# A change to a kernel

A Trainium2 kernel in raw Bass for eight cores. Each change is traced through the code before it is run; then its result is given, and at the end why.

## The inputs

From the reference program:

~~~python
kernel_name = 'mk_seq_preln_d1_jaxref_1024_203db6'
def setup_inputs(seed: int = 0):
    np.random.seed(seed)
    _w = jnp.asarray
    def _L0_attn_setup():
        import jax, jax.numpy as jnp
        import numpy as np
        from math import sqrt
        DIM = 1024
        RANK = 64
        B, T = (4, 4096)
        def _xavier(key, shape):
            fan_in, fan_out = (shape[1], shape[0])
            limit = sqrt(6.0 / (fan_in + fan_out))
            return jax.random.uniform(key, shape, jnp.float32, -limit, limit)
        key = jax.random.key(seed)
        kx, kq, kk, kv = jax.random.split(key, 4)
        return {'x': jax.random.normal(kx, (B, T, DIM), jnp.float32), 'Q': _xavier(kq, (RANK, DIM)), 'K': _xavier(kk, (RANK, DIM)), 'VO': _xavier(kv, (DIM, DIM))}
    _L0_attn_in = _L0_attn_setup()
    def _L0_ffn_setup():
        import jax, jax.numpy as jnp
        import numpy as np
        EPS = 1e-08
        key = jax.random.key(seed)
        kx, kw = jax.random.split(key)
        x = jax.random.normal(kx, (8, 4096, 1024), dtype=jnp.float32)
        weight = jax.random.normal(kw, (1024, 1024), dtype=jnp.float32) * (1.0 / np.sqrt(1024))
        return {'x': x, 'weight': weight}
    _L0_ffn_in = _L0_ffn_setup()
    _d = {
        "L0_attn_x": _L0_attn_in["x"],
        "L0_attn_Q": _L0_attn_in["Q"],
        "L0_attn_K": _L0_attn_in["K"],
        "L0_attn_VO": _L0_attn_in["VO"],
        "L0_ffn_weight": _L0_ffn_in["weight"],
    }
    _x0 = _d["L0_attn_x"]
    _d["L0_attn_x"] = jax.random.normal(jax.random.fold_in(jax.random.key(seed), 1), (4, 4096, 1024), dtype=_x0.dtype)
    del _x0
    return _d
~~~

## The kernel

This version passes the check below. Parts that the changes do not touch are left out, as marked.

~~~python
import numpy as np
import concourse.bass as bass
import concourse.mybir as mybir
from concourse.bass_utils import run_bass_kernel_spmd
from contextlib import ExitStack
F32 = mybir.dt.float32
BF16 = mybir.dt.bfloat16
AX = mybir.AxisListType.X
AF = mybir.ActivationFunctionType
OP = mybir.AluOpType
D = 1024
R = 64
DC = 8
NT = 32
NQ = 16
NG = 8
NB = 4
MAGIC = 12582912.0
S1_EARLY = [(t, j) for j in range(NG) for t in range(4)]
S1_LEAD = [(t, j) for t in range(4, 8) for j in range(NG)]
S1_LATE = [(t, j) for t in range(8, NQ) for j in range(NG)]
S1_ALL = S1_EARLY + S1_LEAD + S1_LATE
S1_BANK = [(2, 3, 6, 7)[s % 4] for s in range(len(S1_EARLY))]
S1_BANK += [4 + s % 4 for s in range(len(S1_LEAD))] + [5 + s % 3 for s in range(len(S1_LATE))]
S1_END = {}
for s, (t, j) in enumerate(S1_ALL):
    S1_END[t // 4] = s + 1
S1_LAG = 6
def s1_bank_free(s):
    return max([u + 1 for u in range(s) if S1_BANK[u] == S1_BANK[s]], default=0)
S1_STEPS = [[] for _ in range(NT + 1)]
for s, (t, j) in enumerate(S1_EARLY):
    S1_STEPS[min(4 * j + 5 + t, NT)].append(s)
def kq_evicted(g):
    return 0 if g < 0 else g + 1 + min(g + 1, NB)
def share(n_items, first, last, slot):
    if not first <= slot <= last:
        return range(0)
    k, n = slot - first, last - first + 1
    return range(n_items * k // n, n_items * (k + 1) // n)
def st_share(n, slot):
    return share(NT, 16, 31, slot) if n == 0 else share(NT, 2, 31, slot)
VO_SLOT = {(t // 4 + 1) * 32 + 8 * (t % 4) + 1: t for t in range(NQ - 4)}
RS_SLOT = {k + 3: t for k, t in VO_SLOT.items()}
AT_SLOT = {k + 7: t for k, t in VO_SLOT.items()}
FF_SLOT = {k + 11: t for k, t in VO_SLOT.items()}
LAST = 32 * NB
WABS_SLOT = {8 + j // 2: (j - 1, j) for j in range(1, DC, 2)}
WTOT_SLOT = 12
WQ_SLOT = {16 + 2 * j: j for j in range(DC)}
TL = NQ - 4
TAIL = [("T", 11), ("V", 12), ("F", 11), ("V", 13), ("V", 14), ("V", 15), ("T", 12), ("F", 12), ("T", 13), ("F", 13),
        ("T", 14), ("F", 14), ("T", 15), ("F", 15)]
PAIRS = [(k, "V", t, 4) for k, t in VO_SLOT.items()] + [(k, "F", t, 4) for k, t in FF_SLOT.items() if k < LAST]
PAIRS = [x[1:] for x in sorted(PAIRS)]
PAIRS += [("V", 12, 2), ("F", 11, 4), ("V", 13, 0), ("V", 14, 4), ("V", 15, 0), ("F", 12, 2), ("F", 13, 4),
          ("F", 14, 2), ("F", 15, 0)]
PAIR_OF = {(kind, t): b for kind, t, b in PAIRS}
def pair_before(kind, t):
    at = [x[:2] for x in PAIRS].index((kind, t))
    same = [x[:2] for x in PAIRS[:at] if x[2] == PAIRS[at][2]]
    return same[-1] if same else None
def build_nc():
    nc = bass.Bass("TRN2", target_bir_lowering=False, dynamic_dma_scratch_size=4096)
    xb = nc.dram_tensor("xb", [128 * NT, D], F32, kind="ExternalInput").ap()
    kq = nc.dram_tensor("kq", [128, DC * 128], F32, kind="ExternalInput").ap()
    vo = nc.dram_tensor("vo", [D, D], F32, kind="ExternalInput").ap()
    wt = nc.dram_tensor("wt", [D, D], F32, kind="ExternalInput").ap()
    y = nc.dram_tensor("y", [128 * NQ, D], F32, kind="ExternalOutput").ap()
    es = ExitStack()
    with es:
        def sb(name, shape, dt=F32):
            return es.enter_context(nc.sbuf_tensor(name, shape, dt))
        def sem(name):
            return es.enter_context(nc.semaphore(name))
        xn = sb("xn", [128, NT * 1024], BF16)
        PT = [sb("PT0", [128, NT * 512], BF16), sb("PT1", [128, NT * 512], BF16)]
        VOc = sb("VOc", [128, DC * 1024], BF16)
        wq = sb("wq", [128, DC * 1024], BF16)
        xkT = sb("xkT", [66, NT * 128], BF16)
        xqT = sb("xqT", [66, NQ * 128], BF16)
        OT = [sb(f"OT{p}", [128, DC * 512], BF16) for p in range(2)]
        hx = [sb(f"hx{p}", [128, D]) for p in range(2)]
        hn = sb("hn", [128, D])
        aq = [sb(f"aq{p}", [128, D], BF16) for p in range(2)]
        aqT = sb("aqT", [128, D], BF16)
        KQT = sb("KQT", [128, DC * 128], BF16)
        ident = sb("ident", [128, 128], BF16)
        ones32 = sb("ones32", [128, 32], BF16)
        onesf = sb("onesf", [128, 128])
# ... lines 91 to 96 left out
        nmr = sb("nmr", [128, NT])
        pmax = sb("pmax", [128, NQ * NG])
        nm = sb("nm", [128, NQ])
        HL = sb("HL", [128, 2 * NQ], BF16)
        ssum = sb("ssum", [128, 512])
        rinv = sb("rinv", [128, NQ])
        asum8 = sb("asum8", [128, 8])
# ... lines 104 to 106 left out
        PT1f = PT[1][:].bitcast(F32)
        xs = [PT1f[:, 1024 * p:1024 * (p + 1)] for p in range(8)]
        xnT = [PT[0][:, 8192 + 4096 * p:8192 + 4096 * (p + 1)] for p in range(2)]
        PT0f = PT[0][:].bitcast(F32)
        hxt = [PT0f[:, 1024 * r:1024 * (r + 1)] for r in range(4)]
        hnt = [PT0f[:, 1024 * r:1024 * (r + 1)] for r in range(4, 8)]
        aTt = [OT[0][:, 1024 * r:1024 * (r + 1)] for r in range(4)]
        def hx_of(t):
            return hx[t % 2][:] if t < TL else hxt[t - TL]
        def aT_of(t):
            return aqT[:] if t < TL else aTt[t - TL]
        pb = [es.enter_context(nc.psum_tensor(f"pb{k}", [128, 512], F32)) for k in range(8)]
# ... lines 119 to 122 left out
        d_r = [sem(f"d_r{p}") for p in range(2)]
        d_o = [sem(f"d_o{p}") for p in range(2)]
        d_t = [sem(f"d_t{r}") for r in range(4)]
        a_hn, v_sc, g_round, a_aq = sem("a_hn"), sem("v_sc"), sem("g_round"), sem("a_aq")
        g_init, g_scaled, g_clip, g_xn = sem("g_init"), sem("g_scaled"), sem("g_clip"), sem("g_xn")
        v_seq = sem("v_seq")
        v_mv, v_nmr, v_s1 = sem("v_mv"), sem("v_nmr"), sem("v_s1")
        a_ln, a_rstd, a_xn, a_xT, a_kq = sem("a_ln"), sem("a_rstd"), sem("a_xn"), sem("a_xT"), sem("a_kq")
        t_xT, t_kq, t_s1 = sem("t_xT"), sem("t_kq"), sem("t_s1")
        v_HL, t_rows, v_rows = sem("v_HL"), sem("t_rows"), sem("v_rows")
        t_st, a_exp, t_pv, a_ot = sem("t_st"), sem("a_exp"), sem("t_pv"), sem("a_ot")
        t_sum, v_ss, t_sr, v_rinv = sem("t_sum"), sem("v_ss"), sem("t_sr"), sem("v_rinv")
        a_wabs, v_wsum, t_wtot, v_ws, a_wq = (sem("a_wabs"), sem("v_wsum"), sem("t_wtot"), sem("v_ws"),
                                              sem("a_wq"))
# ... lines 137 to 148 left out
            def load(t):
                if t >= 2:
                    e.wait_ge(d_o[t % 2], 16 * (t // 2))
                e.dma_start(out=hx[t % 2][:], in_=xb[128 * t:128 * (t + 1), :]).then_inc(d_r[t % 2], 16)
# ... lines 153 to 167 left out
        def _(e):
# ... lines 169 to 181 left out
            for i in range(1, NT, 2):
                e.wait_ge(d_x[i % 8], 16 * (i // 8 + 1))
                e.wait_ge(a_rstd, i // 2 + 1)
                e.tensor_scalar(out=xn[:, 1024 * i:1024 * (i + 1)], in0=xs[i % 8], scalar1=mv[:, 2 * i:2 * i + 1],
                                scalar2=rstd[:, i:i + 1], op0=OP.subtract, op1=OP.mult).then_inc(g_xn, 1)
            e.dma_start(out=VOc[:].rearrange("p (c f) -> p c f", f=1024),
                        in_=vo.rearrange("(c p) f -> p c f", p=128)).then_inc(d_vo, 16)
            e.wait_ge(v_ws, 1)
            for j in range(DC):
                e.tensor_scalar(out=xs[j], in0=xs[j], scalar1=wst[:, 2:3], scalar2=MAGIC,
                                op0=OP.mult, op1=OP.add).then_inc(g_scaled, 1)
                e.wait_ge(g_scaled, j + 1)
                e.tensor_scalar(out=xs[j], in0=xs[j], scalar1=MAGIC + 1.0, scalar2=MAGIC - 1.0,
# ... lines 195 to 201 left out
        def _(e):
            done = [0]
            def own(inst):
                done[0] += 1
                inst.then_inc(v_seq, 1)
            def settle():
                e.wait_ge(v_seq, done[0])
            def half_stats(i, eh):
                p = 12 * (i % 2) + 6 * eh
                own(e.bn_stats(out=st6[:, p:p + 6], in_=xs[i % 8][:, 512 * eh:512 * eh + 512]))
                return done[0]
            def aggregate(i, after):
                p = 12 * (i % 2)
                e.wait_ge(v_seq, after)
                e.bn_aggr(out=mv[:, 2 * i:2 * i + 2], in_=st6[:, p:p + 12]).then_inc(v_mv, 1)
            def shift(k):
                c = slice(2 * k, 2 * k + 2)
                e.wait_ge(a_rstd, k + 1)
                e.scalar_tensor_tensor(out=nmr[:, c], in0=mv[:, 4 * k:4 * k + 4].rearrange("p (t two) -> p t two", two=2)[:, :, 0],
                                       scalar=-1.0, in1=rstd[:, c], op0=OP.mult, op1=OP.mult).then_inc(v_nmr, 1)
            def s1_max(s):
                t, j = S1_ALL[s]
                e.wait_ge(t_s1, s + 1)
                e.reduce_max(out=pmax[:, NG * t + j:NG * t + j + 1], in_=pb[S1_BANK[s]][:], axis=AX).then_inc(v_s1, 1)
            def negmax(n):
                e.wait_ge(v_s1, S1_END[n])
                own(e.tensor_reduce(out=nm[:, 4 * n:4 * n + 4],
                                    in_=pmax[:, 4 * NG * n:4 * NG * (n + 1)].rearrange("p (t j) -> p t j", j=NG),
                                    axis=AX, op=OP.max, negate=True))
                hl = HL[:, 8 * n:8 * n + 8].rearrange("p (t two) -> p t two", two=2)
                settle()
                own(e.tensor_copy(out=hl[:, :, 0], in_=nm[:, 4 * n:4 * n + 4]))
                settle()
                e.tensor_tensor(out=hl[:, :, 1], in0=nm[:, 4 * n:4 * n + 4], in1=hl[:, :, 0],
                                op=OP.subtract).then_inc(v_HL, 1)
            def rows(n):
                e.wait_ge(t_rows, n + 1)
                e.tensor_copy(out=xqT[64:66, 512 * n:512 * n + 512], in_=pb[7][64:66, :]).then_inc(v_rows, 1)
            both = 0
            for i in range(NT):
                e.wait_ge(d_x[i % 8], 16 * (i // 8 + 1))
# ... lines 243 to 250 left out
                if i >= S1_LAG:
                    for s in S1_STEPS[i - S1_LAG]:
                        s1_max(s)
            aggregate(NT - 1, both)
            shift(NT // 2 - 1)
            for now in S1_STEPS[NT - S1_LAG:]:
                for s in now:
                    s1_max(s)
            negmax(0)
            rows(0)
            def weight_scale():
                e.wait_ge(a_wabs, DC)
                e.reduce_sum(out=wst[:, 0:1], in_=asum8[:], axis=AX).then_inc(v_wsum, 1)
                e.wait_ge(t_wtot, 1)
                own(e.tensor_scalar(out=wst[:, 1:2], in0=pb[4][:, 0:1], scalar1=1.0 / (D * D), scalar2=1e-8,
                                    op0=OP.mult, op1=OP.add))
                settle()
                own(e.reciprocal(out=wst[:, 2:3], in_=wst[:, 1:2]))
                e.tensor_scalar_mul(out=wst[:, 3:4], in0=wst[:, 1:2], scalar1=1.0 / 127.0).then_inc(v_ws, 1)
                settle()
            def row_sums(n):
                e.wait_ge(t_sum, n + 1)
                e.tensor_copy(out=ssum[:], in_=pb[7][:]).then_inc(v_ss, 1)
            def row_inv(n):
                e.wait_ge(t_sr, n + 1)
                e.reciprocal(out=rinv[:, 4 * n:4 * n + 4], in_=pb[7][:, 0:4]).then_inc(v_rinv, 1)
            def chain(t):
                p = t % 2
# ... lines 279 to 346 left out
            def out_rows(t):
                h = hx_of(t)
                b = PAIR_OF["F", t]
                e.wait_ge(t_f, t + 1)
                for eh in range(2):
                    c = slice(512 * eh, 512 * eh + 512)
                    e.scalar_tensor_tensor(out=h[:, c], in0=pb[b + eh][:], scalar=tst[:, 8 * t + 7:8 * t + 8],
                                           in1=h[:, c], op0=OP.mult, op1=OP.add).then_inc(v_out, 1)
            for kb in range(NT):
                s1_max(S1_END[0] + kb)
            negmax(1)
            rows(1)
            for n in range(NB):
                for slot in range(8 if n == 0 else 0, 32):
                    k = 32 * n + slot
                    if n == 0:
                        for s in share(2 * NT, 10, 28, slot):
                            s1_max(S1_END[1] + s)
                        if slot == 29:
                            negmax(2)
                            negmax(3)
                        if slot == 31:
                            row_sums(0)
                    if k == WTOT_SLOT:
                        weight_scale()
                    if n >= 1 and slot == 0:
                        row_inv(n - 1)
                    if 1 <= n < 3 and slot == 1:
                        rows(n + 1)
                    if n >= 1 and slot == 4:
                        row_sums(n)
                    if k in VO_SLOT:
# ... lines 379 to 398 left out
        def _(e):
            def rstd_of(k):
                c = slice(2 * k, 2 * k + 2)
                e.wait_ge(v_mv, 2 * k + 2)
                e.activation(out=lnv[:, c], in_=mv[:, 4 * k:4 * k + 4].rearrange("p (t two) -> p t two", two=2)[:, :, 1],
                             func=AF.Ln, bias=eps[:, 0:1]).then_inc(a_ln, 1)
                e.wait_ge(a_ln, k + 1)
                e.activation(out=rstd[:, c], in_=lnv[:, c], func=AF.Exp, scale=-0.5).then_inc(a_rstd, 1)
            def normalise(i):
                e.wait_ge(v_nmr, i // 2 + 1)
                e.activation(out=xn[:, 1024 * i:1024 * (i + 1)], in_=xs[i % 8], func=AF.Identity,
                             bias=nmr[:, i:i + 1], scale=rstd[:, i:i + 1]).then_inc(a_xn, 1)
            def evict_xT(i):
                g, r = divmod(i, 4)
                e.wait_ge(t_xT, i + 1)
                if g >= 2:
                    e.wait_ge(t_kq, g - 1)
                e.copy(out=xnT[g % 2].rearrange("p (c f) -> p c f", f=512)[:, :, 128 * r:128 * r + 128],
                       in_=pbh[4 + i % 2].rearrange("p (c f) -> p c f", f=128)).then_inc(a_xT, 1)
            def evict_kq(g):
                e.wait_ge(t_kq, g + 1)
                e.copy(out=xkT[0:64, 512 * g:512 * g + 512], in_=pb[g % 2][0:64, :]).then_inc(a_kq, 1)
                if g < NB:
                    e.mul(out=xqT[0:64, 512 * g:512 * g + 512], in_=pb[g % 2][64:128, :],
                          mul=1.0 / 32.0).then_inc(a_kq, 1)
            e.wait_ge(g_init, 8)
            rstd_of(0)
            for i in range(NT):
                if i % 2 == 0 and i + 2 < NT:
# ... lines 428 to 431 left out
                    evict_xT(i - 1)
                if i >= 5 and i % 4 == 1:
                    evict_kq(i // 4 - 1)
            evict_xT(NT - 1)
            evict_kq(NG - 1)
            def exps(n, kb):
                e.wait_ge(t_st, NT * n + kb + 1)
                if n == 1 and kb % 4 == 0:
                    e.wait_ge(a_wq, kb // 4 + 1)
                if n >= 2 and kb == 0:
                    e.wait_ge(t_pv, DC * (n - 1))
                    e.wait_ge(t_sum, n - 1)
                e.activation(out=PT[n % 2][:, 512 * kb:512 * kb + 512], in_=pb[2 + kb % 2][:],
                             func=AF.Exp).then_inc(a_exp, 1)
            def evict_ot(n, c):
                e.wait_ge(t_pv, DC * n + c + 1)
                if n >= 2 and c == 0:
                    e.wait_ge(t_vo, 4 * (n - 1))
                e.copy(out=OT[n % 2][:, 512 * c:512 * c + 512], in_=pb[c % 2][:]).then_inc(a_ot, 1)
            def weight_abs(j):
                e.wait_ge(d_w[j], 16)
                if j:
                    e.wait_ge(a_wabs, j)
                e.activation(out=hn[:], in_=xs[j], func=AF.Abs, accum_out=asum8[:, j:j + 1]).then_inc(a_wabs, 1)
            def weight_quant(j):
                e.wait_ge(g_clip, j + 1)
                e.activation(out=wq[:, 1024 * j:1024 * (j + 1)], in_=xs[j], func=AF.Copy, bias=-MAGIC).then_inc(a_wq, 1)
            def rstd2(t):
                s = tst[:, 8 * t:8 * t + 8]
                e.wait_ge(v_mv2, t + 1)
                e.activation(out=s[:, 3:4], in_=s[:, 1:2], func=AF.Ln, bias=eps[:, 0:1]).then_inc(a_ln2, 1)
                e.wait_ge(a_ln2, t + 1)
                e.activation(out=s[:, 3:4], in_=s[:, 3:4], func=AF.Exp, scale=-0.5).then_inc(a_rstd2, 1)
            def evict_aT(t):
                e.wait_ge(t_aT, t + 1)
                if t < TL:
                    if t:
                        e.wait_ge(t_f, t)
                else:
                    e.wait_ge(t_vo, TL)
                e.copy(out=aT_of(t), in_=pbh[6]).then_inc(a_aT, 1)
            def rounded(t):
                e.wait_ge(g_round, t - TL + 1)
                e.wait_ge(t_aT, t - 1)
                e.activation(out=aq[t % 2][:], in_=hnt[t - TL], func=AF.Copy, bias=-MAGIC).then_inc(a_aq, 1)
            def centre(t):
                e.wait_ge(v_mv2, t + 1)
                e.activation(out=hnt[t - TL], in_=hxt[t - TL], func=AF.Identity, bias=tst[:, 8 * t:8 * t + 1],
                             scale=-1.0).then_inc(a_hn, 1)
            for kb in range(NT):
                exps(0, kb)
            evict_ot(0, 0)
            evict_ot(0, 1)
            for n in range(NB):
                for slot in range(8 if n == 0 else 0, 32):
                    k = 32 * n + slot
                    if slot % 4 == 3:
                        evict_ot(n, slot // 4)
                    if k in WQ_SLOT:
                        weight_quant(WQ_SLOT[k])
# ... lines 492 to 519 left out
        def _(e):
            def xpose(i):
                e.wait_ge((a_xn, g_xn)[i % 2], i // 2 + 1)
                if i >= 2:
                    e.wait_ge(a_xT, i - 1)
                for j in range(DC):
                    last = e.transpose(pbh[4 + i % 2][:, 128 * j:128 * j + 128],
                                       xn[:, 1024 * i + 128 * j:1024 * i + 128 * j + 128], ident[:])
                last.then_inc(t_xT, 1)
            def project(g):
                e.wait_ge(a_xT, 4 * g + 4)
                if g >= 2:
                    e.wait_ge(a_kq, kq_evicted(g - 2))
                for c in range(DC):
                    last = e.matmul(pb[g % 2][:], KQT[:, 128 * c:128 * c + 128], xnT[g % 2][:, 512 * c:512 * c + 512],
                                    start=(c == 0), stop=(c == DC - 1))
                last.then_inc(t_kq, 1)
            def s1(s):
                t, j = S1_ALL[s]
                e.wait_ge(a_kq, kq_evicted(max(t // 4, j)))
                if s1_bank_free(s):
                    e.wait_ge(v_s1, s1_bank_free(s))
                e.matmul(pb[S1_BANK[s]][:], xqT[0:66, 128 * t:128 * t + 128], xkT[0:66, 512 * j:512 * j + 512],
                         start=True, stop=True).then_inc(t_s1, 1)
            def rows(n):
                e.wait_ge(v_HL, n + 1)
                if n >= 2:
                    e.wait_ge(v_rinv, n - 1)
                for r in range(4):
                    t = 4 * n + r
                    last = e.matmul(pb[7][64:66, 128 * r:128 * r + 128], HL[:, 2 * t:2 * t + 2], ident[:],
                                    start=True, stop=True)
                last.then_inc(t_rows, 1)
            def st(n, kb):
                e.wait_ge(v_rows, n + 1)
                if NT * n + kb >= 2:
                    e.wait_ge(a_exp, NT * n + kb - 1)
                else:
                    e.wait_ge(v_s1, max(u + 1 for u in range(len(S1_EARLY)) if S1_BANK[u] == 2 + kb))
                e.matmul(pb[2 + kb % 2][:], xkT[0:66, 128 * kb:128 * kb + 128], xqT[0:66, 512 * n:512 * n + 512],
                         start=True, stop=True).then_inc(t_st, 1)
            def pv(n, c, kb):
                if kb == 0 and DC * n + c >= 2:
                    e.wait_ge(a_ot, DC * n + c - 1)
                if c < 1:
                    e.wait_ge(a_exp, NT * n + kb + 1)
                last = e.matmul(pb[c % 2][:], xn[:, 1024 * kb + 128 * c:1024 * kb + 128 * c + 128],
                                PT[n % 2][:, 512 * kb:512 * kb + 512], start=(kb == 0), stop=(kb == NT - 1))
                if kb == NT - 1:
                    last.then_inc(t_pv, 1)
            def sums(n):
                if n == 0:
                    e.wait_ge(v_s1, len(S1_ALL))
                elif n < 3:
                    e.wait_ge(v_rows, n + 2)
                else:
                    e.wait_ge(v_rinv, n)
                for r in range(8):
                    for q in range(4):
                        last = e.matmul(pb[7][32 * q:32 * q + 32, :], ones32[:],
                                        PT[n % 2][:, 512 * (4 * r + q):512 * (4 * r + q) + 512],
                                        start=(r == 0), stop=(r == 7))
                last.then_inc(t_sum, 1)
            def sum_rows(n):
                e.wait_ge(v_ss, n + 1)
                for r in range(4):
                    last = e.matmul(pb[7][:, r:r + 1], ssum[:, 128 * r:128 * r + 128], sel[:], start=True, stop=True)
                last.then_inc(t_sr, 1)
            def pair_free(kind, t):
                prev = pair_before(kind, t)
                if prev is None:
                    e.wait_ge(v_ws, 1)
                elif prev[0] == "V":
                    e.wait_ge(v_hop, 2 * prev[1] + 2)
                else:
                    e.wait_ge(v_out, 2 * prev[1] + 2)
            def proj_out(t):
# ... lines 597 to 599 left out
                if t == 0:
                    e.wait_ge(d_vo, 16)
                for c in range(DC):
                    e.wait_ge(a_ot, DC * n + c + 1)
                    for eh in range(2):
                        last = e.matmul(pb[b + eh][:], OT[n % 2][:, 512 * c + 128 * r:512 * c + 128 * r + 128],
                                        VOc[:, 1024 * c + 512 * eh:1024 * c + 512 * eh + 512],
                                        start=(c == 0), stop=(c == DC - 1))
                last.then_inc(t_vo, 1)
            def apose(t):
                if t < TL:
                    e.wait_ge(v_aq, t + 1)
                else:
                    e.wait_ge(a_aq, t - TL + 1)
                if t:
                    e.wait_ge(a_aT, t)
                for j in range(DC):
                    last = e.transpose(pbh[6][:, 128 * j:128 * j + 128], aq[t % 2][:, 128 * j:128 * j + 128], ident[:])
                last.then_inc(t_aT, 1)
            def ffn(t):
                b = PAIR_OF["F", t]
                e.wait_ge(a_aT, t + 1)
                if t == 0:
                    e.wait_ge(a_wq, DC)
                pair_free("F", t)
                for j in range(DC):
                    for oh in range(2):
                        last = e.matmul(pb[b + oh][:], aT_of(t)[:, 128 * j:128 * j + 128],
                                        wq[:, 1024 * j + 512 * oh:1024 * j + 512 * oh + 512],
                                        start=(j == 0), stop=(j == DC - 1))
                last.then_inc(t_f, 1)
# ... lines 631 to 635 left out
                    project(i // 4 - 1)
                for s in S1_STEPS[i]:
                    s1(s)
            project(NG - 1)
            for s in S1_STEPS[NT]:
                s1(s)
            rows(0)
            st(0, 0)
            st(0, 1)
            for kb in range(NT):
                pv(0, 0, kb)
                pv(0, 1, kb)
                if kb + 2 < NT:
                    st(0, kb + 2)
                s1(S1_END[0] + kb)
            for n in range(NB):
                for slot in range(8 if n == 0 else 0, 32):
                    k = 32 * n + slot
                    now = share(2 * NT, 10, 28, slot) if n == 0 else range(0)
                    for kb in range(8):
                        pv(n, slot // 4, 8 * (slot % 4) + kb)
                        if kb % 2 == 1 and kb // 2 < len(now):
                            s1(S1_END[1] + now[kb // 2])
                    if n == 0:
                        if slot == 9:
                            rows(1)
                            e.wait_ge(v_rows, 2)
                        if slot == 31:
                            sums(0)
                    if k == WTOT_SLOT:
                        e.wait_ge(v_wsum, 1)
                        e.matmul(pb[4][:, 0:1], onesf[:], wst[:, 0:1], start=True, stop=True).then_inc(t_wtot, 1)
                    if n >= 1 and slot == 0:
                        sum_rows(n - 1)
                    if 1 <= n < 3 and slot == 1:
                        rows(n + 1)
                    if n >= 1 and slot == 4:
                        sums(n)
                    if n + 1 < NB:
# ... lines 675 to 691 left out
_NC_CACHE = {}
def get_nc():
    if "nc" not in _NC_CACHE:
        _NC_CACHE["nc"] = build_nc()
    return _NC_CACHE["nc"]
# ... lines 697 to 719 left out
~~~

## The check

Each version is built for the chip and then run in the instruction-level simulator with its race detector on. The run must end, and the outputs must be finite and agree with the reference within bounds. A version can fail by a data race, a semaphore race, a deadlock, NaN or inf, wrong values, a read of memory that it has not written, or a refusal by the build. The simulator fills memory that was never written with NaN and refuses most reads of bytes that still belong to an earlier tile. The race detector takes semaphore waits and drains, with what follows from them, as order. Queue order serves between TensorE's matmuls and transposes, except in the row-tile case below; on another engine it does not order a compute instruction's write after an earlier compute instruction's read, whatever the distance. It also counts as data races, when nothing orders them, two engines on one PSUM bank and 32-partition quadrant, reads included; two matmuls from different row tiles of one tiling mode into one bank and quadrant; and two Pool instructions in which different Q7 cores both read or both write the same 16 partitions, the cores being counted from each operand's start partition. A wait on an engine's compute instruction covers its earlier compute instructions. Most reads of SBUF or PSUM bytes last written under another tensor's name are refused, padding included.

## Change 1, to the kernel above

~~~diff
--- before.py
+++ after.py
@@ -17,20 +17,26 @@
 NB = 4
 MAGIC = 12582912.0
 S1_EARLY = [(t, j) for j in range(NG) for t in range(4)]
-S1_LEAD = [(t, j) for t in range(4, 8) for j in range(NG)]
-S1_LATE = [(t, j) for t in range(8, NQ) for j in range(NG)]
-S1_ALL = S1_EARLY + S1_LEAD + S1_LATE
-S1_BANK = [(2, 3, 6, 7)[s % 4] for s in range(len(S1_EARLY))]
-S1_BANK += [4 + s % 4 for s in range(len(S1_LEAD))] + [5 + s % 3 for s in range(len(S1_LATE))]
+S1_LATE = [(t, j) for t in range(4, NQ) for j in range(NG)]
+S1_ALL = S1_EARLY + S1_LATE
+S1_LEAD = 20
+S1_BANK = [(2, 3, 6, 7)[s % 4] for s in range(12)] + [6 + s % 2 for s in range(20)]
+S1_BANK += [(4, 6, 7)[s % 3] for s in range(S1_LEAD)] + [5 + s % 3 for s in range(64 - S1_LEAD)] + [7] * 32
 S1_END = {}
 for s, (t, j) in enumerate(S1_ALL):
     S1_END[t // 4] = s + 1
-S1_LAG = 6
+S1_LAG = 5
+SPLIT = 12
+ROWS_STEP = 17
+ST_STEP = {18 + kb // 3: range(3 * (kb // 3), 3 * (kb // 3) + 3) for kb in range(SPLIT)}
+PV_STEP = {20 + r: range(3 * r, 3 * r + 3) for r in range(4)}
+PV_STEP.update({24 + r: range(12 + 8 * r, 20 + 8 * r) for r in range(8)})
+PV_REST = 76
 def s1_bank_free(s):
     return max([u + 1 for u in range(s) if S1_BANK[u] == S1_BANK[s]], default=0)
 S1_STEPS = [[] for _ in range(NT + 1)]
 for s, (t, j) in enumerate(S1_EARLY):
-    S1_STEPS[min(4 * j + 5 + t, NT)].append(s)
+    S1_STEPS[min(4 * j + 5 + (t // 2 if j < 3 else t), NT)].append(s)
 def kq_evicted(g):
     return 0 if g < 0 else g + 1 + min(g + 1, NB)
 def share(n_items, first, last, slot):
@@ -38,8 +44,17 @@
         return range(0)
     k, n = slot - first, last - first + 1
     return range(n_items * k // n, n_items * (k + 1) // n)
+def s1_share(n, slot):
+    if n == 0 and slot < 12:
+        return [len(S1_EARLY) + S1_LEAD + 3 * (slot - 8) + k for k in range(3)]
+    if n == 0:
+        return [len(S1_EARLY) + 32 + k for k in share(32, 12, 29, slot)]
+    late = [5, 6, 7, 8, 13, 14, 15, 16, 21, 22, 23, 24, 29, 30, 31]
+    if n == 1 and slot in late:
+        return [len(S1_EARLY) + 64 + k for k in share(32, 0, len(late) - 1, late.index(slot))]
+    return []
 def st_share(n, slot):
-    return share(NT, 16, 31, slot) if n == 0 else share(NT, 2, 31, slot)
+    return share(NT, 17, 31, slot) if n == 0 else share(NT, 2, 31, slot)
 VO_SLOT = {(t // 4 + 1) * 32 + 8 * (t % 4) + 1: t for t in range(NQ - 4)}
 RS_SLOT = {k + 3: t for k, t in VO_SLOT.items()}
 AT_SLOT = {k + 7: t for k, t in VO_SLOT.items()}
@@ -47,7 +62,7 @@
 LAST = 32 * NB
 WABS_SLOT = {8 + j // 2: (j - 1, j) for j in range(1, DC, 2)}
 WTOT_SLOT = 12
-WQ_SLOT = {16 + 2 * j: j for j in range(DC)}
+WQ_SLOT = {17 + 2 * j: j for j in range(DC)}
 TL = NQ - 4
 TAIL = [("T", 11), ("V", 12), ("F", 11), ("V", 13), ("V", 14), ("V", 15), ("T", 12), ("F", 12), ("T", 13), ("F", 13),
         ("T", 14), ("F", 14), ("T", 15), ("F", 15)]
@@ -97,6 +112,9 @@
         nmr = sb("nmr", [128, NT])
         pmax = sb("pmax", [128, NQ * NG])
         nm = sb("nm", [128, NQ])
+        nm1 = sb("nm1", [128, 4])
+        fdif = sb("fdif", [128, 4])
+        fexp = sb("fexp", [128, 4])
         HL = sb("HL", [128, 2 * NQ], BF16)
         ssum = sb("ssum", [128, 512])
         rinv = sb("rinv", [128, NQ])
@@ -107,6 +125,8 @@
         PT1f = PT[1][:].bitcast(F32)
         xs = [PT1f[:, 1024 * p:1024 * (p + 1)] for p in range(8)]
         xnT = [PT[0][:, 8192 + 4096 * p:8192 + 4096 * (p + 1)] for p in range(2)]
+        O1 = [wq[:].bitcast(F32)[:, 512 * c:512 * (c + 1)] for c in range(DC)]
+        factor = hn[:, 0:512]
         PT0f = PT[0][:].bitcast(F32)
         hxt = [PT0f[:, 1024 * r:1024 * (r + 1)] for r in range(4)]
         hnt = [PT0f[:, 1024 * r:1024 * (r + 1)] for r in range(4, 8)]
@@ -123,6 +143,8 @@
         d_r = [sem(f"d_r{p}") for p in range(2)]
         d_o = [sem(f"d_o{p}") for p in range(2)]
         d_t = [sem(f"d_t{r}") for r in range(4)]
+        t_o1, a_o1, g_o1, v_ot, v_fd, a_fx, v_D, t_F, a_F = (sem("t_o1"), sem("a_o1"), sem("g_o1"), sem("v_ot"), sem("v_fd"), sem("a_fx"),
+                                                       sem("v_D"), sem("t_F"), sem("a_F"))
         a_hn, v_sc, g_round, a_aq = sem("a_hn"), sem("v_sc"), sem("g_round"), sem("a_aq")
         g_init, g_scaled, g_clip, g_xn = sem("g_init"), sem("g_scaled"), sem("g_clip"), sem("g_xn")
         v_seq = sem("v_seq")
@@ -186,6 +208,10 @@
                                 scalar2=rstd[:, i:i + 1], op0=OP.subtract, op1=OP.mult).then_inc(g_xn, 1)
             e.dma_start(out=VOc[:].rearrange("p (c f) -> p c f", f=1024),
                         in_=vo.rearrange("(c p) f -> p c f", p=128)).then_inc(d_vo, 16)
+            e.wait_ge(a_F, 1)
+            for c in range(DC):
+                e.wait_ge(a_o1, c + 1)
+                e.tensor_tensor(out=O1[c], in0=O1[c], in1=factor, op=OP.mult).then_inc(g_o1, 1)
             e.wait_ge(v_ws, 1)
             for j in range(DC):
                 e.tensor_scalar(out=xs[j], in0=xs[j], scalar1=wst[:, 2:3], scalar2=MAGIC,
@@ -223,20 +249,38 @@
                 t, j = S1_ALL[s]
                 e.wait_ge(t_s1, s + 1)
                 e.reduce_max(out=pmax[:, NG * t + j:NG * t + j + 1], in_=pb[S1_BANK[s]][:], axis=AX).then_inc(v_s1, 1)
+            def high_low(n, src):
+                hl = HL[:, 8 * n:8 * n + 8].rearrange("p (t two) -> p t two", two=2)
+                settle()
+                own(e.tensor_copy(out=hl[:, :, 0], in_=src))
+                settle()
+                e.tensor_tensor(out=hl[:, :, 1], in0=src, in1=hl[:, :, 0], op=OP.subtract).then_inc(v_HL, 1)
             def negmax(n):
                 e.wait_ge(v_s1, S1_END[n])
                 own(e.tensor_reduce(out=nm[:, 4 * n:4 * n + 4],
                                     in_=pmax[:, 4 * NG * n:4 * NG * (n + 1)].rearrange("p (t j) -> p t j", j=NG),
                                     axis=AX, op=OP.max, negate=True))
-                hl = HL[:, 8 * n:8 * n + 8].rearrange("p (t two) -> p t two", two=2)
-                settle()
-                own(e.tensor_copy(out=hl[:, :, 0], in_=nm[:, 4 * n:4 * n + 4]))
-                settle()
-                e.tensor_tensor(out=hl[:, :, 1], in0=nm[:, 4 * n:4 * n + 4], in1=hl[:, :, 0],
-                                op=OP.subtract).then_inc(v_HL, 1)
-            def rows(n):
-                e.wait_ge(t_rows, n + 1)
-                e.tensor_copy(out=xqT[64:66, 512 * n:512 * n + 512], in_=pb[7][64:66, :]).then_inc(v_rows, 1)
+                high_low(n, nm[:, 4 * n:4 * n + 4])
+            def negmax_first():
+                e.wait_ge(v_s1, SPLIT)
+                own(e.tensor_reduce(out=nm1[:], in_=pmax[:, 0:4 * NG].rearrange("p (t j) -> p t j", j=NG)[:, :, 0:SPLIT // 4],
+                                    axis=AX, op=OP.max, negate=True))
+                high_low(0, nm1[:])
+            def rows(n, nth, bank):
+                e.wait_ge(t_rows, nth)
+                e.tensor_copy(out=xqT[64:66, 512 * n:512 * n + 512], in_=pb[bank][64:66, :]).then_inc(v_rows, 1)
+            def factors():
+                e.tensor_tensor(out=fdif[:], in0=nm[:, 0:4], in1=nm1[:], op=OP.subtract).then_inc(v_fd, 1)
+            def factor_diagonals():
+                e.wait_ge(a_fx, 1)
+                for r in range(4):
+                    e.tensor_scalar(out=ssum[:, 128 * r:128 * r + 128], in0=ident[:], scalar1=fexp[:, r:r + 1],
+                                    scalar2=None, op0=OP.mult).then_inc(v_D, 1)
+            def join(c):
+                e.wait_ge(t_pv, c + 1)
+                e.wait_ge(g_o1, c + 1)
+                e.tensor_tensor(out=OT[0][:, 512 * c:512 * c + 512], in0=pb[c % 2][:], in1=O1[c],
+                                op=OP.add).then_inc(v_ot, 1)
             both = 0
             for i in range(NT):
                 e.wait_ge(d_x[i % 8], 16 * (i // 8 + 1))
@@ -251,13 +295,19 @@
                 if i >= S1_LAG:
                     for s in S1_STEPS[i - S1_LAG]:
                         s1_max(s)
+                        if s == SPLIT - 1:
+                            negmax_first()
+                if i == ROWS_STEP + S1_LAG:
+                    rows(0, 1, 0)
             aggregate(NT - 1, both)
             shift(NT // 2 - 1)
             for now in S1_STEPS[NT - S1_LAG:]:
                 for s in now:
                     s1_max(s)
             negmax(0)
-            rows(0)
+            factors()
+            rows(0, 2, 3)
+            factor_diagonals()
             def weight_scale():
                 e.wait_ge(a_wabs, DC)
                 e.reduce_sum(out=wst[:, 0:1], in_=asum8[:], axis=AX).then_inc(v_wsum, 1)
@@ -270,7 +320,12 @@
                 settle()
             def row_sums(n):
                 e.wait_ge(t_sum, n + 1)
-                e.tensor_copy(out=ssum[:], in_=pb[7][:]).then_inc(v_ss, 1)
+                if n == 0:
+                    own(e.tensor_tensor(out=ssum[:], in0=pb[6][:], in1=factor, op=OP.mult))
+                    settle()
+                    e.tensor_tensor(out=ssum[:], in0=pb[7][:], in1=ssum[:], op=OP.add).then_inc(v_ss, 1)
+                else:
+                    e.tensor_copy(out=ssum[:], in_=pb[7][:]).then_inc(v_ss, 1)
             def row_inv(n):
                 e.wait_ge(t_sr, n + 1)
                 e.reciprocal(out=rinv[:, 4 * n:4 * n + 4], in_=pb[7][:, 0:4]).then_inc(v_rinv, 1)
@@ -352,27 +407,35 @@
                     c = slice(512 * eh, 512 * eh + 512)
                     e.scalar_tensor_tensor(out=h[:, c], in0=pb[b + eh][:], scalar=tst[:, 8 * t + 7:8 * t + 8],
                                            in1=h[:, c], op0=OP.mult, op1=OP.add).then_inc(v_out, 1)
-            for kb in range(NT):
-                s1_max(S1_END[0] + kb)
-            negmax(1)
-            rows(1)
+            for k in range(S1_LEAD):
+                s1_max(len(S1_EARLY) + k)
+            join(0)
+            join(1)
             for n in range(NB):
                 for slot in range(8 if n == 0 else 0, 32):
                     k = 32 * n + slot
+                    if n < 2:
+                        for s in s1_share(n, slot):
+                            s1_max(s)
+                            if s + 1 == S1_END[1]:
+                                negmax(1)
                     if n == 0:
-                        for s in share(2 * NT, 10, 28, slot):
-                            s1_max(S1_END[1] + s)
-                        if slot == 29:
+                        if slot == 13:
+                            rows(1, 3, 4)
+                        if slot % 4 == 3 and slot >= 11:
+                            join(slot // 4)
+                        if slot == 30:
                             negmax(2)
-                            negmax(3)
                         if slot == 31:
                             row_sums(0)
+                    if k == 64:
+                        negmax(3)
                     if k == WTOT_SLOT:
                         weight_scale()
                     if n >= 1 and slot == 0:
                         row_inv(n - 1)
                     if 1 <= n < 3 and slot == 1:
-                        rows(n + 1)
+                        rows(n + 1, n + 3, 7)
                     if n >= 1 and slot == 4:
                         row_sums(n)
                     if k in VO_SLOT:
@@ -417,10 +480,22 @@
                        in_=pbh[4 + i % 2].rearrange("p (c f) -> p c f", f=128)).then_inc(a_xT, 1)
             def evict_kq(g):
                 e.wait_ge(t_kq, g + 1)
-                e.copy(out=xkT[0:64, 512 * g:512 * g + 512], in_=pb[g % 2][0:64, :]).then_inc(a_kq, 1)
+                e.copy(out=xkT[0:64, 512 * g:512 * g + 512], in_=pb[1][0:64, :]).then_inc(a_kq, 1)
                 if g < NB:
-                    e.mul(out=xqT[0:64, 512 * g:512 * g + 512], in_=pb[g % 2][64:128, :],
+                    e.mul(out=xqT[0:64, 512 * g:512 * g + 512], in_=pb[1][64:128, :],
                           mul=1.0 / 32.0).then_inc(a_kq, 1)
+            def exps(n, kb):
+                e.wait_ge(t_st, NT * n + kb + 1)
+                if n == 1 and kb % 4 == 0:
+                    e.wait_ge(a_wq, kb // 4 + 1)
+                if n >= 2 and kb == 0:
+                    e.wait_ge(t_pv, DC * (n - 1))
+                    e.wait_ge(t_sum, n - 1)
+                e.activation(out=PT[n % 2][:, 512 * kb:512 * kb + 512], in_=pb[2 + kb % 2][:],
+                             func=AF.Exp).then_inc(a_exp, 1)
+            def evict_o1(c):
+                e.wait_ge(t_o1, c + 1)
+                e.copy(out=O1[c], in_=pb[0][:]).then_inc(a_o1, 1)
             e.wait_ge(g_init, 8)
             rstd_of(0)
             for i in range(NT):
@@ -432,17 +507,21 @@
                     evict_xT(i - 1)
                 if i >= 5 and i % 4 == 1:
                     evict_kq(i // 4 - 1)
+                for kb in ST_STEP.get(i - 1, []):
+                    exps(0, kb)
+                for u in PV_STEP.get(i - 1, []):
+                    if u % SPLIT == SPLIT - 1:
+                        evict_o1(u // SPLIT)
             evict_xT(NT - 1)
+            for u in PV_STEP[NT - 1]:
+                if u % SPLIT == SPLIT - 1:
+                    evict_o1(u // SPLIT)
             evict_kq(NG - 1)
-            def exps(n, kb):
-                e.wait_ge(t_st, NT * n + kb + 1)
-                if n == 1 and kb % 4 == 0:
-                    e.wait_ge(a_wq, kb // 4 + 1)
-                if n >= 2 and kb == 0:
-                    e.wait_ge(t_pv, DC * (n - 1))
-                    e.wait_ge(t_sum, n - 1)
-                e.activation(out=PT[n % 2][:, 512 * kb:512 * kb + 512], in_=pb[2 + kb % 2][:],
-                             func=AF.Exp).then_inc(a_exp, 1)
+            for u in range(PV_REST, SPLIT * DC):
+                if u % SPLIT == SPLIT - 1:
+                    evict_o1(u // SPLIT)
+            e.wait_ge(v_fd, 1)
+            e.activation(out=fexp[:], in_=fdif[:], func=AF.Exp).then_inc(a_fx, 1)
             def evict_ot(n, c):
                 e.wait_ge(t_pv, DC * n + c + 1)
                 if n >= 2 and c == 0:
@@ -452,9 +531,10 @@
                 e.wait_ge(d_w[j], 16)
                 if j:
                     e.wait_ge(a_wabs, j)
-                e.activation(out=hn[:], in_=xs[j], func=AF.Abs, accum_out=asum8[:, j:j + 1]).then_inc(a_wabs, 1)
+                e.activation(out=aq[0][:], in_=xs[j], func=AF.Abs, accum_out=asum8[:, j:j + 1]).then_inc(a_wabs, 1)
             def weight_quant(j):
                 e.wait_ge(g_clip, j + 1)
+                e.wait_ge(v_ot, j + 1)
                 e.activation(out=wq[:, 1024 * j:1024 * (j + 1)], in_=xs[j], func=AF.Copy, bias=-MAGIC).then_inc(a_wq, 1)
             def rstd2(t):
                 s = tst[:, 8 * t:8 * t + 8]
@@ -478,14 +558,16 @@
                 e.wait_ge(v_mv2, t + 1)
                 e.activation(out=hnt[t - TL], in_=hxt[t - TL], func=AF.Identity, bias=tst[:, 8 * t:8 * t + 1],
                              scale=-1.0).then_inc(a_hn, 1)
-            for kb in range(NT):
+            exps(0, SPLIT)
+            exps(0, SPLIT + 1)
+            e.wait_ge(t_F, 1)
+            e.copy(out=factor, in_=pb[5][:]).then_inc(a_F, 1)
+            for kb in range(SPLIT + 2, NT):
                 exps(0, kb)
-            evict_ot(0, 0)
-            evict_ot(0, 1)
             for n in range(NB):
                 for slot in range(8 if n == 0 else 0, 32):
                     k = 32 * n + slot
-                    if slot % 4 == 3:
+                    if n and slot % 4 == 3:
                         evict_ot(n, slot // 4)
                     if k in WQ_SLOT:
                         weight_quant(WQ_SLOT[k])
@@ -528,10 +610,10 @@
                 last.then_inc(t_xT, 1)
             def project(g):
                 e.wait_ge(a_xT, 4 * g + 4)
-                if g >= 2:
-                    e.wait_ge(a_kq, kq_evicted(g - 2))
+                if g >= 1:
+                    e.wait_ge(a_kq, kq_evicted(g - 1))
                 for c in range(DC):
-                    last = e.matmul(pb[g % 2][:], KQT[:, 128 * c:128 * c + 128], xnT[g % 2][:, 512 * c:512 * c + 512],
+                    last = e.matmul(pb[1][:], KQT[:, 128 * c:128 * c + 128], xnT[g % 2][:, 512 * c:512 * c + 512],
                                     start=(c == 0), stop=(c == DC - 1))
                 last.then_inc(t_kq, 1)
             def s1(s):
@@ -541,44 +623,72 @@
                     e.wait_ge(v_s1, s1_bank_free(s))
                 e.matmul(pb[S1_BANK[s]][:], xqT[0:66, 128 * t:128 * t + 128], xkT[0:66, 512 * j:512 * j + 512],
                          start=True, stop=True).then_inc(t_s1, 1)
-            def rows(n):
-                e.wait_ge(v_HL, n + 1)
-                if n >= 2:
-                    e.wait_ge(v_rinv, n - 1)
+            def rows(n, nth, bank):
+                e.wait_ge(v_HL, nth)
                 for r in range(4):
                     t = 4 * n + r
-                    last = e.matmul(pb[7][64:66, 128 * r:128 * r + 128], HL[:, 2 * t:2 * t + 2], ident[:],
+                    last = e.matmul(pb[bank][64:66, 128 * r:128 * r + 128], HL[:, 2 * t:2 * t + 2], ident[:],
                                     start=True, stop=True)
                 last.then_inc(t_rows, 1)
             def st(n, kb):
-                e.wait_ge(v_rows, n + 1)
+                if n:
+                    e.wait_ge(v_rows, n + 2)
+                else:
+                    e.wait_ge(v_rows, 1 if kb < SPLIT else 2)
                 if NT * n + kb >= 2:
                     e.wait_ge(a_exp, NT * n + kb - 1)
                 else:
-                    e.wait_ge(v_s1, max(u + 1 for u in range(len(S1_EARLY)) if S1_BANK[u] == 2 + kb))
+                    e.wait_ge(v_s1, SPLIT)
                 e.matmul(pb[2 + kb % 2][:], xkT[0:66, 128 * kb:128 * kb + 128], xqT[0:66, 512 * n:512 * n + 512],
                          start=True, stop=True).then_inc(t_st, 1)
+            def pv_first(u):
+                c, kb = divmod(u, SPLIT)
+                if kb == 0 and c:
+                    e.wait_ge(a_o1, c)
+                if c == 0:
+                    e.wait_ge(a_exp, kb + 1)
+                last = e.matmul(pb[0][:], xn[:, 1024 * kb + 128 * c:1024 * kb + 128 * c + 128],
+                                PT[0][:, 512 * kb:512 * kb + 512], start=(kb == 0), stop=(kb == SPLIT - 1))
+                if kb == SPLIT - 1:
+                    last.then_inc(t_o1, 1)
             def pv(n, c, kb):
-                if kb == 0 and DC * n + c >= 2:
-                    e.wait_ge(a_ot, DC * n + c - 1)
+                first = SPLIT if n == 0 else 0
+                if kb == first:
+                    if n == 0:
+                        if c == 0:
+                            e.wait_ge(a_o1, DC)
+                        elif c == 1:
+                            e.wait_ge(a_kq, kq_evicted(NG - 1))
+                        else:
+                            e.wait_ge(v_ot, c - 1)
+                    elif n == 1 and c < 2:
+                        e.wait_ge(v_ot, DC - 1 + c)
+                    else:
+                        e.wait_ge(a_ot, DC * (n - 1) + c - 1)
                 if c < 1:
                     e.wait_ge(a_exp, NT * n + kb + 1)
                 last = e.matmul(pb[c % 2][:], xn[:, 1024 * kb + 128 * c:1024 * kb + 128 * c + 128],
-                                PT[n % 2][:, 512 * kb:512 * kb + 512], start=(kb == 0), stop=(kb == NT - 1))
+                                PT[n % 2][:, 512 * kb:512 * kb + 512], start=(kb == first), stop=(kb == NT - 1))
                 if kb == NT - 1:
                     last.then_inc(t_pv, 1)
             def sums(n):
                 if n == 0:
-                    e.wait_ge(v_s1, len(S1_ALL))
+                    e.wait_ge(v_s1, S1_END[2])
+                    for r in range(SPLIT // 4):
+                        for q in range(4):
+                            e.matmul(pb[6][32 * q:32 * q + 32, :], ones32[:],
+                                     PT[0][:, 512 * (4 * r + q):512 * (4 * r + q) + 512],
+                                     start=(r == 0), stop=(r == SPLIT // 4 - 1))
                 elif n < 3:
-                    e.wait_ge(v_rows, n + 2)
+                    e.wait_ge(v_rows, n + 3)
                 else:
                     e.wait_ge(v_rinv, n)
-                for r in range(8):
+                first = SPLIT // 4 if n == 0 else 0
+                for r in range(first, 8):
                     for q in range(4):
                         last = e.matmul(pb[7][32 * q:32 * q + 32, :], ones32[:],
                                         PT[n % 2][:, 512 * (4 * r + q):512 * (4 * r + q) + 512],
-                                        start=(r == 0), stop=(r == 7))
+                                        start=(r == first), stop=(r == 7))
                 last.then_inc(t_sum, 1)
             def sum_rows(n):
                 e.wait_ge(v_ss, n + 1)
@@ -600,7 +710,10 @@
                 if t == 0:
                     e.wait_ge(d_vo, 16)
                 for c in range(DC):
-                    e.wait_ge(a_ot, DC * n + c + 1)
+                    if n == 0:
+                        e.wait_ge(v_ot, c + 1)
+                    else:
+                        e.wait_ge(a_ot, DC * (n - 1) + c + 1)
                     for eh in range(2):
                         last = e.matmul(pb[b + eh][:], OT[n % 2][:, 512 * c + 128 * r:512 * c + 128 * r + 128],
                                         VOc[:, 1024 * c + 512 * eh:1024 * c + 512 * eh + 512],
@@ -636,30 +749,50 @@
                     project(i // 4 - 1)
                 for s in S1_STEPS[i]:
                     s1(s)
+                if i == ROWS_STEP:
+                    rows(0, 1, 0)
+                for kb in ST_STEP.get(i, []):
+                    st(0, kb)
+                for u in PV_STEP.get(i, []):
+                    pv_first(u)
             project(NG - 1)
+            for u in range(PV_REST, PV_REST + 8):
+                pv_first(u)
             for s in S1_STEPS[NT]:
                 s1(s)
-            rows(0)
-            st(0, 0)
-            st(0, 1)
-            for kb in range(NT):
+            for u in range(PV_REST + 8, SPLIT * DC):
+                pv_first(u)
+            rows(0, 2, 3)
+            st(0, SPLIT)
+            st(0, SPLIT + 1)
+            for kb in range(SPLIT, NT):
                 pv(0, 0, kb)
                 pv(0, 1, kb)
+                if kb == SPLIT + 1:
+                    e.wait_ge(v_D, 4)
+                    e.matmul(pb[5][:], onesf[:], ssum[:], start=True, stop=True).then_inc(t_F, 1)
                 if kb + 2 < NT:
                     st(0, kb + 2)
-                s1(S1_END[0] + kb)
+                s1(len(S1_EARLY) + kb - SPLIT)
+            e.wait_ge(a_F, 1)
             for n in range(NB):
                 for slot in range(8 if n == 0 else 0, 32):
                     k = 32 * n + slot
-                    now = share(2 * NT, 10, 28, slot) if n == 0 else range(0)
-                    for kb in range(8):
-                        pv(n, slot // 4, 8 * (slot % 4) + kb)
-                        if kb % 2 == 1 and kb // 2 < len(now):
-                            s1(S1_END[1] + now[kb // 2])
+                    now = s1_share(n, slot)
                     if n == 0:
-                        if slot == 9:
-                            rows(1)
-                            e.wait_ge(v_rows, 2)
+                        mine = range(SPLIT + 5 * (slot % 4), SPLIT + 5 * (slot % 4) + 5)
+                    else:
+                        mine = range(8 * (slot % 4), 8 * (slot % 4) + 8)
+                    for at, kb in enumerate(mine):
+                        pv(n, slot // 4, kb)
+                        if at % 2 == 1 and at // 2 < len(now):
+                            s1(now[at // 2])
+                    for s in now[len(mine) // 2:]:
+                        s1(s)
+                    if n == 0:
+                        if slot == 13:
+                            e.wait_ge(v_ws, 1)
+                            rows(1, 3, 4)
                         if slot == 31:
                             sums(0)
                     if k == WTOT_SLOT:
@@ -668,7 +801,8 @@
                     if n >= 1 and slot == 0:
                         sum_rows(n - 1)
                     if 1 <= n < 3 and slot == 1:
-                        rows(n + 1)
+                        e.wait_ge(v_rinv, n)
+                        rows(n + 1, n + 3, 7)
                     if n >= 1 and slot == 4:
                         sums(n)
                     if n + 1 < NB:
~~~

### Trace

1. The hunks in order.
- Constants: `S1_BANK`, `S1_LAG` 6 to 5, `SPLIT = 12`, `ROWS_STEP = 17`, `ST_STEP`, `PV_STEP`; steps for j < 3 come earlier.
- `s1_share`, `st_share` from 17, `WQ_SLOT` one slot later.
- New `nm1`, `fdif`, `fexp`; `O1` is an fp32 view of `wq`; `factor` is `hn[:, 0:512]`; nine semaphores.
- Pool: `O1[c]` times `factor`, giving `g_o1`.
- VectorE: `high_low`, `negmax_first`, `rows(n, nth, bank)`, `factors`, `factor_diagonals`, `join`, a two-part `row_sums(0)`, later negmax places.
- ScalarE: `evict_kq` from bank 1 only, exps and `evict_o1` inside the front loop, Abs into `aq[0]`, a `v_ot` wait before quantising.
- TensorE: project in bank 1, first `rows` in bank 0, `st` and `pv_first` in the front loop, the second `rows(0)` in bank 3, sums split over banks 6 and 7.

2. Table counts. `S1_BANK` has 12 + 20 + 20 + 44 + 32 = 128 entries, matching 16 × 8 in `S1_ALL`. `ST_STEP` gives step 18 kb 0..2, up to step 21 kb 9..11. `PV_STEP` covers u 0..11 at steps 20 to 23 and u 12..75 at steps 24 to 31; `PV_REST = 76` starts the remaining 20 of 96. The counts agree.

3. Schedule of the first scores. For s = 4j + t, j < 3 runs at 4j + 5 + t // 2, so s = 11 is at step 14. For j = 3 the step is 17 + t: s = 12 at 17, s = 13 at 18, s = 14 at 19, s = 15 at 20. VectorE takes step 14 at i = 19, calls `negmax_first()`, and `v_HL` becomes 1. TensorE runs `rows(0, 1, 0)` at step 17 after s1(12). VectorE runs its `rows(0, 1, 0)` at i = 17 + 5 = 22.

4. Does step 17 deadlock? TensorE waits for `v_HL` 1 from VectorE i = 19. The printed waits there need `t_s1` 12 (step 14) and tile 19's load. ScalarE holds at evict_xT of a later tile, after the rstd work for that pair. At step 18 `st(0, 0)` waits for `v_rows` 1 from i = 22; ScalarE reaches the matching exps only at its i = 19. By the printed waits no cycle forms; the front loops are partly left out.

5. Bank 0 and banks 2 and 3. The first rows matmul writes `pb[0][64:66, ...]`; project no longer uses bank 0. `pv_first(0)` overwrites it at step 20, after `st(0, 0)` waited for `v_rows` 1, so VectorE's read is finished. `st(0, 0)` enters bank 2 behind `e.wait_ge(v_s1, SPLIT)`, and s ≥ 12 uses banks 6 and 7. For the second rows in bank 3, `pv_first` waited for `a_exp` 12, and `st(0, 13)` waits for `v_rows` 2. These close.

6. The destination of VectorE's rows is SBUF: `out=xqT[64:66, 512 * n:512 * n + 512]`, so columns 0..511 for n = 0. Which instructions read those bytes? `st(0, kb)` reads `xqT[0:66, 0:512]`. So does s1, whose operand is `xqT[0:66, 128 * t:128 * t + 128]`, for t = 0..3. The starting version ran `rows(0)` after every t < 4 score. Here 20 of those scores remain from s = 12 on.

7. Is s1(12) ordered against that write? It precedes the rows matmuls on TensorE, and VectorE waits for `t_rows` 1, which covers earlier TensorE instructions. Ordered.

8. Is s1(13) ordered? It runs at step 18, after the rows matmuls and before `st(0, 0)`. Its own waits are `a_kq` kq_evicted(3) = 8 and, as bank 7 was last used by s = 11, `v_s1` 12. VectorE reaches `v_s1` 12 at i = 19, before its rows copy at i = 22. Neither wait includes `v_rows`. The step's xpose(18) waits for `a_xn` 10, which stands on `v_nmr` 10 and thus the shift of pair 9, and for `a_xT` 17. Pair 9 is tiles 18 and 19, two pairs before the tile pair of i = 22. No later VectorE result is implied by these waits.

9. The other direction: can VectorE's copy be held until s1(13) is finished? At i = 22 it has taken `S1_STEPS[17]`, which is s = 12 only, so `t_s1` 13 is seen; s1(13) is the fourteenth increment, and its maximum is taken at i = 23. `e.wait_ge(t_rows, nth)` with nth = 1 covers only what precedes the rows matmuls. `a_rstd` and tile loads carry ScalarE and DMA progress from before s1(13); `st(0, 0)`'s wait on `v_rows` stands after s1(13) and orders nothing earlier. The VectorE write of `xqT[64:66, 128:256]` and TensorE's read by s1(13) therefore have no order. The Trainium skill states in its architecture overview that engines run in parallel and synchronise only through semaphores, and calls unsynchronised access to one memory a real hazard.

10. Could the values hide it? s1(14) and later come after `st(0, 0)` has waited for `v_rows` 1, so they read the shift nm1 and their maxima are of shifted scores. The estimate `nm` then mixes both kinds. `fexp` is exp(nm − nm1), so the join still rescales consistently, and the shift cancels in the softmax unless exps overflow. Values may survive; the race does not depend on them.

11. Remaining places, briefly. `O1[c]` is written by ScalarE under `wq`'s own name before Pool reads it behind `a_o1`; weight_quant waits for `v_ot` j + 1 before overwriting. `factor` is read by Pool, then by VectorE's `row_sums(0)`, which settles. Exps 0..11 end at column 6144, below `xnT`'s 8192; exp 16 follows `evict_kq(7)`, hence `t_kq` 8. Bank 4's first late score follows project(7), which waited for `a_xT` 32. In `row_sums(0)` each instruction has one PSUM tensor input, which the Trainium skill's PSUM page allows. `join` likewise has one. The chain's own use of `hn` is left out.

12. Forecast: no printed wait is seen to close a cycle, and space growth is 48 bytes per partition. The strongest finding is step 9's missing order, present on every schedule because it is structural: s1(13) reads rows 64 and 65 of `xqT` while VectorE's early rows copy writes them. The race detector should report a data race. Wrong maxima from shifted scores come second, probably harmless to the output.

Verdict before the run: it fails with a data race (chance of passing: 5 in 100).

### Result

The version failed with a data race.

~~~text
RaceCondition: Single-core race (core 0)
READ(xqT) without proper synchronization with prior op WRITE(xqT) which is DVE instruction #95, but this READ is only synchronized with DVE instructions through #92.
Prior Instruction I-484 : DVE TensorCopy out=[dt.bfloat16@xqT_set+131072:[[2048, 2], [1, 512]]] in=[dt.float32@pb0_set+32768:[[512, 2], [1, 512]]]  update:S[v_rows]++1
Current Instruction I-2335 :  PE Matmult out=[dt.float32@pb7_set:[[512, 128], [1, 512]]] in=[dt.bfloat16@xkT_set+1536:[[4096, 66], [1, 512]], dt.bfloat16@xqT_set+128:[[2048, 66], [1, 128]]] start_tensor_calc=True stop_tensor_calc=True tile_size=(128, 128) tile_position=(0, 0)  update:S[t_s1]++1
~~~

## Trying a fix

Steps 8 and 9 found it: I-2335 (xkT+1536, xqT+128, pb7) is s1(13), I-484 the early rows copy. Scores need only partitions 0 to 63. Bank 7 also lacks waits: s1(96) on v_ss 2, sum_rows(1) on v_s1 128. Likely, exps(1, 16) precedes weight_quant(4).

~~~diff
--- before.py
+++ after.py
@@ -55,5 +55,8 @@
     return []
 def st_share(n, slot):
-    return share(NT, 17, 31, slot) if n == 0 else share(NT, 2, 31, slot)
+    if n == 0:
+        k = 2 * (slot - 17)
+        return range(k, NT if slot == 31 else k + 2) if slot >= 17 else range(0)
+    return share(NT, 2, 31, slot)
 VO_SLOT = {(t // 4 + 1) * 32 + 8 * (t % 4) + 1: t for t in range(NQ - 4)}
 RS_SLOT = {k + 3: t for k, t in VO_SLOT.items()}
@@ -622,5 +625,7 @@
                 if s1_bank_free(s):
                     e.wait_ge(v_s1, s1_bank_free(s))
-                e.matmul(pb[S1_BANK[s]][:], xqT[0:66, 128 * t:128 * t + 128], xkT[0:66, 512 * j:512 * j + 512],
+                if s == S1_END[2]:
+                    e.wait_ge(v_ss, 2)
+                e.matmul(pb[S1_BANK[s]][:], xqT[0:64, 128 * t:128 * t + 128], xkT[0:64, 512 * j:512 * j + 512],
                          start=True, stop=True).then_inc(t_s1, 1)
             def rows(n, nth, bank):
@@ -693,4 +698,6 @@
             def sum_rows(n):
                 e.wait_ge(v_ss, n + 1)
+                if n == 1:
+                    e.wait_ge(v_s1, len(S1_ALL))
                 for r in range(4):
                     last = e.matmul(pb[7][:, r:r + 1], ssum[:, 128 * r:128 * r + 128], sel[:], start=True, stop=True)
~~~

s1 no longer reads partitions 64 and 65, so the race goes and the maxima stay unshifted. The two waits order bank 7 around row_sums(1) and s1_max(127); VectorE reaches both without later TensorE work. st_share now puts kb = 4j at slot 17 + 2j, so weight_quant(j) can precede its exps. New risks are the 64-row tiling of s1 and left-out users of st_share; another hidden fault weighs most. Chance of passing: 77 in 100.

The patched version passed the check.

The run confirms the patch as a whole; it was not run on a chip. The patch cures the fault: scores no longer read the partitions that the copy writes, and the early exps stay. It adds two waits of TensorE on VectorE, and `st_share` puts four blocks at slot 31, where it put three. "Likely, exps(1, 16) precedes weight_quant(4)" guessed at left-out ScalarE lines. Neither that hunk nor the bank 7 waits were tested alone.

## Why change 1 failed

The case turns on a rule that the Trainium skill's architecture overview gives: engines synchronise only through semaphores, and unsynchronised access to one memory is a real hazard. A wait placed on a later instruction, here `st(0, 0)`, orders nothing before it. The starting kernel was protected because VectorE ran `rows(0)` after `negmax(0)`, hence after all 32 early scores. The same waits are missing on a chip.

The trace in hindsight. The forecast was right, and steps 8 and 9 decided it. Recounted, step 17 + 1, bank 7 with s = 11 as its last user, `a_kq` 8, pair 9 and `t_rows` 1 all hold.

Step 8's "No later VectorE result is implied by these waits" looks false. The message puts PE's knowledge at #92, three before the copy, so it reaches past pair 9's shift. The likely path is `a_xn` 10, which also covers the `rstd_of` that ScalarE runs before normalise(18); for pair 10 that waits for `v_mv` 22, though those lines are partly left out. The knowledge still stops short of the copy, so the conclusion stands.

Step 5 is false in "s ≥ 12 uses banks 6 and 7": that holds for s = 12 to 31; s = 32 uses bank 4, and bank 5 comes later. Banks 2 and 3 stay free of them, so its conclusion stands.

Step 4 rested on partly left-out front loops. Step 10's shifted maxima are a second flaw, whose harmlessness was not run; the patched version lacks it, because its scores contract over partitions 0 to 63 only.

The trace also missed two orders in bank 7 that the message does not report. In the failing version sums(1) fills the bank at slot 4 of n = 1, and s1(96) overwrites it at slot 5 behind `v_s1` 94; no printed wait covers VectorE's `row_sums(1)` copy. Then sum_rows(1) writes the bank behind `v_ss` 2, while s1_max(127), at slot 31, may still read it. The patched version waits for `v_ss` 2 and `v_s1` 128 there.

It likely missed a deadlock as well. The failing `st_share` puts kb = 16 at slot 24, while `WQ_SLOT` puts weight_quant(4) at slot 25. If ScalarE's left-out lines call its exps by `st_share`, exps(1, 16) waits for `a_wq` 5, which only a later instruction of the same queue can give. No run showed this.

To carry over. When a write to part of a shared operand is moved ahead of some of its readers, list every such reader on the other engine and check that its waits, or those before it in its queue, reach the write, or else that the write waits for the reader; a wait that stands on a later instruction orders nothing before it.
